# A change to a kernel

A Trainium2 kernel in raw Bass. Each change is traced through the code before it is run; then its result is given, and at the end why.

## The inputs

The reference program's inputs, by name, type and shape:

~~~text
x: float32 [4, 512, 512]
fside_BxS2xS2_0: float32 [4, 512, 512]
ctx_1024: float32 [4, 512, 256]
L0_attn_q_weight: float32 [512, 512]
L0_attn_k_weight: float32 [512, 512]
L0_attn_v_weight: float32 [512, 512]
L0_attn_o_weight: float32 [512, 512]
L0_attn_q_bias: float32 [512]
L0_attn_k_bias: float32 [512]
L0_attn_v_bias: float32 [512]
L0_attn_o_bias: float32 [512]
L0_ffn_router_w: float32 [8, 512]
L0_ffn_w1: float32 [2048, 512]
L0_ffn_b1: float32 [2048]
L0_ffn_w2: float32 [512, 2048]
L0_ffn_b2: float32 [512]
~~~

## The kernel

This version passes the check below. Parts that the changes do not touch are left out, as marked.

~~~python
from contextlib import ExitStack
import concourse.bass as bass
from concourse import mybir
F32, BF16, F16, U32 = mybir.dt.float32, mybir.dt.bfloat16, mybir.dt.float16, mybir.dt.uint32
ALU, ACT, AX = mybir.AluOpType, mybir.ActivationFunctionType, mybir.AxisListType
RMAX = bass.bass_isa.ReduceOp.max
P = 128
B, S, D = 4, 512, 512
T = B * S
NT = T // P
CT = D // P
HEADS, DH = 32, 16
CHUNK = 64
NC = T // CHUNK
GH = 4
NG = HEADS // GH
NI = B * NG
KB = S // P
# ... lines 19 to 21 left out
W_TOP, H_TOP = 2.0 ** 14, 2.0 ** 15
X_NORM = 23.0
HALVES = ((0, 0), (0, 1), (1, 0))
E, CAP, FF = 8, 128, 2048
SLOTS = E * CAP
ST = SLOTS // P
FT = FF // P
FFH = D // 2
# ... lines 30 to 39 left out
class Own:
    def __init__(self, eng, sem):
        self.eng, self.sem, self.n = eng, sem, 0
    def __call__(self, ins):
        self.n += 1
        ins.then_inc(self.sem, 1)
        self.eng.wait_ge(self.sem, self.n)
def decoder_kernel(nc, x, fside, ctxw, wq, wk, wv, wo, wt, brows, router, w1, b1, w2, b2, out):
    ctx = ExitStack()
    with ctx:
        def sb(name, shape, dt=F32):
            return ctx.enter_context(nc.sbuf_tensor(name, shape, dt))
        def sem(name):
            return ctx.enter_context(nc.semaphore(name))
        def dram(name, shape, dt=F32):
            return nc.dram_tensor(name, shape, dt, kind="Internal").ap()
        slab = [sb(f"slab{i}", [P, 8192]) for i in range(5)]
        WB = sb("WB", [P, 4, CT, D], BF16)
        X = slab[0][:, :].rearrange("p (t d) -> p t d", d=D)
# ... lines 59 to 78 left out
        CTX = slab[1][:, :].rearrange("p (g q) -> p g q", q=S)
# ... lines 80 to 87 left out
        LSTEPS = 2 * B
# ... lines 89 to 105 left out
        LH = [tiles(m, 4096, D) for m in OWN_SLAB]
# ... lines 107 to 112 left out
        WRAW1 = slab[2][:, :].rearrange("p (c f) -> p c f", c=CT)
        WRAW2 = slab[1][:, :].rearrange("p (j o) -> p j o", o=D)
        def halves(ap, n):
            return ap.bitcast(F16).rearrange("p (s n f) -> p s n f", s=2, n=n)
        W1T, W2T = halves(slab[3][:, :], CT), halves(slab[4][:, :], FT)
# ... lines 118 to 125 stand in the diff
        EARLY = NI - RING
        ROWS_A = (B - 1) * NG * GH
        WOT = sb("WOT", [P, CT, D])
        HB = sb("HB", [P, 4, D])
        SWV, SWO = sb("SWV", [P, D]), sb("SWO", [P, D])
        identf, ones = sb("identf", [P, P]), sb("ones", [P, P])
# ... lines 132 to 136 left out
        mv = sb("mv", [P, NT, 2])
        ve, rstd, half = sb("ve", [P, NT]), sb("rstd", [P, NT]), sb("half", [P, NT])
# ... lines 139 to 161 left out
        def route(*shape, dt=F32):
            n = 1
            for d in shape:
                n *= d
            words = n if dt != BF16 else n // 2
            a = wbf[:, at[0]:at[0] + words]
            at[0] += words
            if dt != F32:
                a = a.bitcast(dt)
            names = "abcd"[:len(shape)]
            return a.rearrange(f"p ({' '.join(names)}) -> p {' '.join(names)}",
                               **{k: v for k, v in zip(names[1:], shape[1:])}) if len(shape) > 1 else a
        tri, onesb = route(P, dt=BF16), route(P, dt=BF16)
        RWT = route(CT, 32)
        LG, PR = route(NT, E), route(NT, E)
        mxl = route(NT)
        TOP, IDX = route(NT, E), route(NT, E, dt=U32)
        idxf = route(2, NT)
# ... lines 180 to 193 stand in the diff
        LGT = route(S)
        assert at[0] <= 4096
        b1col = sb("b1col", [P, FT])
        fsum = small["cmax"][:, 0:3]
        fsumb = small["cmax"][:, 15:16]
        spare = small["cmax"][:, 16:17]
        ftop = small["cmax"][:, 3:6]
        froot = small["cmax"][:, 6:8]
        fbound = small["cmax"][:, 8:10]
        fw = small["cmax"][:, 10:12]
        fback1, fhid, fback2 = (small["cmax"][:, n:n + 1] for n in (12, 13, 14))
        b2row = WOT[:, 0]
        YR = WOT[:, 1:3]
        PS = ctx.enter_context(nc.psum_tensor("PS", [P, 8, 512], F32))
        WTRB = PS[:, 4:6, :].rearrange("p a b -> p (a b)").bitcast(BF16).rearrange("p (i o) -> p i o", i=CT)
        QKS = [dram(f"{n}_split", [3, NI, 2 * DH, 2, S], F16) for n in "qk"]
# ... lines 210 to 214 left out
        def bc(ap):
            return ap.unsqueeze(2).broadcast_to([P, ap.shape[1], CHUNK])
# ... lines 217 to 226 left out
        x_in = [sem(f"x_in{b}") for b in range(B)]
        w_in = [sem(f"w_in{m}") for m in range(4)]
        b_in, wt_in, dgi_ready, hot_ready, swi_ready, swi_out = (
            sem(n) for n in ("b_in", "wt_in", "dgi_ready", "hot_ready", "swi_ready", "swi_out"))
        hot_mm, dgo_ready = sem("hot_mm"), sem("dgo_ready")
        dve_own, pool_own = sem("dve_own"), sem("pool_own")
        consts = sem("consts")
        sw_ready, w_scaled, wi_ready, wb_tr, wb_out = (
            sem(n) for n in ("sw_ready", "w_scaled", "wi_ready", "wb_tr", "wb_out"))
        ve_ready, rstd_ready, rows_ready, rows_tr, rows_out = (
            sem(n) for n in ("ve_ready", "rstd_ready", "rows_ready", "rows_tr", "rows_out"))
        tm_ready, tmax_ready, qs_ready, q_dve, q_act, q_step = (
            sem(n) for n in ("tm_ready", "tmax_ready", "qs_ready", "q_dve", "q_act", "q_step"))
        cbt_ready, dg_ready, swrow_ready, cb_ready, cbp_ready, ab_ready = (
            sem(n) for n in ("cbt_ready", "dg_ready", "swrow_ready", "cb_ready", "cbp_ready", "ab_ready"))
        qk_mm, qk_scaled, qk_h, qk_l = (sem(n) for n in ("qk_mm", "qk_scaled", "qk_h", "qk_l"))
        bound_ready, bounds_ready, scale_ready, kp_ready, identh_ready = (
            sem(n) for n in ("bound_ready", "bounds_ready", "scale_ready", "kp_ready", "identh_ready"))
        split_out = [sem(f"split_out{r}") for r in range(3)]
        v_mm, v_scaled = sem("v_mm"), sem("v_scaled")
        qk_in = [sem(f"qk_in{r}") for r in range(RING)]
        s_ready, s_free, ms_ready, mt_ready, mt_copied = (
            sem(n) for n in ("s_ready", "s_free", "ms_ready", "mt_ready", "mt_copied"))
        mrow_in = [sem("mrow_in0"), sem("mrow_in1")]
        st_ready, probs, vst_ready, pv_done, cx_copied = (
            sem(n) for n in ("st_ready", "probs", "vst_ready", "pv_done", "cx_copied"))
        cx_out = [sem("cx_out0"), sem("cx_out1")]
        den_in = [sem("den_in0"), sem("den_in1")]
        rd_ready, rb_mm = sem("rd_ready"), sem("rb_mm")
        norm_done = sem("norm_done")
        o_mm, o_scaled, x1_done = (sem(n) for n in ("o_mm", "o_scaled", "x1_done"))
        lw_in = [sem(f"lw_in{n}") for n in range(4)]
        l_xabs, l_wabs, l_h2, l_max, l_maxt, l_ratio, l_root, l_roots, l_row, l_xs, l_scale, l_xscaled, l_scaled, l_xq, l_wq, l_qt, l_rowt, l_out = (
            sem("l_" + n) for n in ("xabs", "wabs", "h2", "max", "maxt", "ratio", "root", "roots", "row", "xs", "scale", "xscaled", "scaled", "xq", "wq", "qt",
                                    "rowt", "out"))
        l_wmax, l_mm, l_h, l_silu = sem("l_wmax"), sem("l_mm"), sem("l_h"), sem("l_silu")
        x2_done, x2_out, w1_in, w2_in, b12_in, rw_in = (
# ... lines 264 to 271 stand in the diff
            sem(n) for n in ("sq_ready", "b1_ready", "f_mm", "f_sum", "f_top", "f_scales", "wt_lo", "x_lo", "gelu_done", "hid_lo"))
        f1_mm, gelu_out, f2_mm, y_ready, y_out = (sem(n) for n in ("f1_mm", "gelu_out", "f2_mm", "y_ready", "y_out"))
        def steps(eng, body):
            for i in range(RING):
                body(i, i)
# ... lines 277 to 311 left out
        def _(sp):
# ... lines 313 to 315 left out
            def load_x(b):
                sp.dma_start(X[:, 4 * b:4 * b + 4], x[b].rearrange("(t p) d -> p t d", p=P)).then_inc(x_in[b], 16)
# ... lines 318 to 329 left out
            def load_qk(i, r):
                for a in range(2):
                    for m, dst in enumerate((QP, KP)):
                        src = QKS[m][:, bass.ds(i, 1), DH * a:DH * a + DH].rearrange("s i j h q -> j (s i) (h q)")
                        sp.dma_start(dst[LOW * a:LOW * a + MROW, r].rearrange("p h q -> p (h q)"),
                                     src).then_inc(qk_in[r], 16)
# ... lines 336 to 360 left out
            def send_context(i, r):
                sp.wait_ge(cx_copied, i + 1)
                g = (i - r % 2) // 2 if isinstance(i, int) else (i - r % 2) * S
                for h in range(GH):
                    p0 = 64 * (r % 2) + DH * h
                    dst = CTX[p0:p0 + DH, g] if isinstance(i, int) else slab[1][p0:p0 + DH, bass.ds((i - r % 2) * (S // 2), S)]
                    sp.dma_start(dst, CXS[32 * h:32 * h + DH, r % 2]).then_inc(cx_out[r % 2], 16)
# ... lines 368 to 385 left out
            for n in range(LSTEPS):
                if n >= 4:
                    sp.wait_ge(l_wq, n - 3)
                src = (fside, ctxw)[layer(n)][batch(n)]
                sp.dma_start(LW[chain(n)][layer(n)], src.rearrange("(o p) d -> p o d", p=P)).then_inc(lw_in[n % 4], 16)
            sp.wait_ge(l_wmax, LSTEPS)
            sp.dma_start(RWRAW[0:E], router).then_inc(rw_in, 16)
            sp.dma_start(b1col[:, :], b1.rearrange("(j p) -> p j", p=P), allow_slow_non_contiguous=True).then_inc(b12_in, 16)
            sp.dma_start(b2row, b2.unsqueeze(0).broadcast_to([P, D])).then_inc(b12_in, 16)
            sp.wait_ge(x2_done, 3)
            sp.dma_start(WRAW1, w1.rearrange("(c p) f -> p c f", p=P)).then_inc(w1_in, 16)
            for k, b in enumerate((0, 2, 1, 3)):
                sp.wait_ge(x2_done, k + 1)
                sp.dma_start(out[b].rearrange("(t p) d -> p t d", p=P), X[:, 4 * b:4 * b + 4]).then_inc(x2_out, 16)
            sp.wait_ge(logit_mm, B)
            sp.dma_start(WRAW2, w2.rearrange("(j p) o -> p j o", p=P)).then_inc(w2_in, 16)
            sp.wait_ge(y_out, 16 * ST)
        @block.gpsimd
        def _(pool):
            own = Own(pool, pool_own)
            own(nc.gpsimd.memset(identf[:, :], 0.0))
            nc.gpsimd.affine_select(out=identf[:, :], in_=identf[:, :], compare_op=ALU.not_equal, fill=1.0, base=0,
                                    pattern=[[-1, P]], channel_multiplier=1).then_inc(consts, 1)
            own(nc.gpsimd.memset(half[:, :], -0.5))
            nc.gpsimd.memset(ones[:, :], 1.0).then_inc(consts, 1)
            own(nc.gpsimd.memset(rnd[:, 0:1], ROUND))
            nc.gpsimd.memset(rnd[:, 1:2], -ROUND).then_inc(consts, 1)
            def diagonal(dst, scale, signal):
                nc.gpsimd.tensor_tensor(dst.rearrange("p (o q) -> p o q", q=P),
                                        identf[:, :].unsqueeze(1).broadcast_to([P, CT, P]),
                                        scale.unsqueeze(2).broadcast_to([P, CT, P]), ALU.mult).then_inc(signal, 1)
# ... lines 417 to 422 left out
            nc.gpsimd.affine_select(out=below[:, :], in_=below[:, :], compare_op=ALU.is_ge, fill=0.0, base=-1,
                                    pattern=[[-1, 2]], channel_multiplier=1).then_inc(consts, 1)
# ... lines 425 to 445 left out
            def body(i, r):
                wait(pool, pv_done, KB * (i - 1))
                src = slab[4][:, bass.ds(i * (KB * 64), KB * 64)].rearrange("p (k h j) -> p k h j", k=KB, h=GH)
                for k in range(KB):
                    ins = nc.gpsimd.tensor_copy(VST[:, r % 2, k, :, 0:DH], src[:, k])
                ins.then_inc(vst_ready, 1)
                if isinstance(i, int) and i in (EARLY, EARLY + 1):
                    n = 64 * (i - EARLY)
                    nc.gpsimd.tensor_copy(SPREAD.rearrange("p (r j) -> p r j", j=DH)[:, n:n + 64],
                                          identf[:, n:n + 64].unsqueeze(2).broadcast_to([P, 64, DH])).then_inc(consts, 1)
# ... lines 456 to 471 left out
            def inv_std_of(b, k):
                pool.wait_ge(ve_ready, k)
                t = slice(KB * b, KB * b + KB)
                nc.gpsimd.tensor_tensor(rstd[:, t], ve[:, t], half[:, t], ALU.pow).then_inc(rstd_ready, 1)
            inv_std_of(1, 5)
            pool.wait_ge(l_max, LSTEPS)
            pool.wait_ge(l_wmax, LSTEPS)
            own(nc.gpsimd.memset(tri[:, :], 1.0))
# ... lines 480 to 491 stand in the diff
                nc.gpsimd.tensor_tensor(froot[:, k:k + 1], froot[:, k:k + 1], half[:, 0:1], ALU.pow).then_inc(f_top, 1)
            root_of_norm(0)
            pool.wait_ge(sid_ready, 2)
            pool.wait_ge(x2_out, 16 * B)
            rows = out.rearrange("b s d -> (b s) d")
# ... lines 497 to 504 stand in the diff
                nc.gpsimd.indirect_dma_start(rows, bass.IndirectOffsetOnAxis(sid[:, t:t + 1], 0), XG[:, t], None,
                                             bounds_check=T - 1, oob_is_err=False).then_inc(y_out, 16)
        @block.vector
        def _(dve):
            own = Own(dve, dve_own)
            dve.wait_ge(consts, 1)
            own(nc.vector.tensor_copy(identb[:, :], identf[:, :]))
            def weight(m):
                dve.wait_ge(w_in[m], 16)
                own(nc.vector.tensor_reduce(wamax[:, :], WR[:, m % 2], AX.X, ALU.max, apply_absolute_value=True))
                own(nc.vector.tensor_scalar(sw[:, m], wamax[:, :], 1.0 / QMAX, 1e-9, ALU.mult, ALU.max))
                nc.vector.reciprocal(swi[:, m], sw[:, m]).then_inc(sw_ready, 1)
            def statistics(lo, hi):
                for t in range(lo, hi):
                    ins = nc.vector.bn_stats(stats[:, t], X[:, t])
                own(ins)
            def moments(lo, hi):
                for t in range(NT):
                    if lo <= t // KB % 2 < hi:
                        ins = nc.vector.bn_aggr(mv[:, t], stats[:, t])
                own(ins)
                nc.vector.tensor_scalar(by_chain(ve[:, :])[:, :, lo:hi], by_chain(mv[:, :, 1])[:, :, lo:hi], LN_EPS, None,
                                        ALU.add).then_inc(ve_ready, 1)
            def moments_of(b):
                for t in range(KB * b, KB * b + KB):
                    ins = nc.vector.bn_aggr(mv[:, t], stats[:, t])
                own(ins)
                nc.vector.tensor_scalar(ve[:, KB * b:KB * b + KB], mv[:, KB * b:KB * b + KB, 1], LN_EPS, None,
                                        ALU.add).then_inc(ve_ready, 1)
            def normal_rows(k, tiles, first=0):
                for n, t in enumerate(tiles, first):
                    if n >= 4:
                        dve.wait_ge(rows_tr, NT * (k - 1) + n - 3)
                    nc.vector.tensor_scalar(HB[:, n % 4], X[:, t], mv[:, t, 0:1], rstd[:, t:t + 1],
                                            ALU.subtract, ALU.mult).then_inc(rows_ready, 1)
            def extremes(b):
                lo, hi = b * BCN // B, (b + 1) * BCN // B
                _, v = quantised(lo, hi)
                nc.vector.tensor_reduce(small["mx"][:, lo:hi], v, AX.X, ALU.max)
                own(nc.vector.tensor_reduce(small["mn"][:, lo:hi], v, AX.X, ALU.min))
            def bound_of_scores():
                dve.wait_ge(b_in, 16)
                own(nc.vector.memset(bound[:, :], 0.0))
                own(nc.vector.tensor_reduce(bound[:, 0:2], sw[:, 0:2], AX.X, ALU.max))
# ... lines 549 to 745 left out
            def largest_of_tiles(dst, a, signal):
                own(nc.vector.tensor_tensor(a[:, 0:2], a[:, 0:2], a[:, 2:4], ALU.max))
                nc.vector.tensor_tensor(dst, a[:, 0], a[:, 1], ALU.max).then_inc(signal, 1)
# ... lines 749 to 768 left out
            def both_roots(n):
# ... lines 770 to 772 left out
                nc.vector.reciprocal(roots[:, 0, 0:ic], roots[:, 1, 0:ic]).then_inc(l_roots, 1)
# ... lines 774 to 779 left out
            def steps_of_rounding(n):
# ... lines 781 to 785 left out
                nc.vector.reciprocal(lin[c], lsc[c]).then_inc(l_scale, 1)
# ... lines 787 to 793 left out
            def finish(n):
# ... lines 795 to 798 left out
                else:
                    b = batch(n)
                    dve.wait_ge(l_h, 4 * n + 4)
                    nc.vector.tensor_tensor(X[:, 4 * b:4 * b + 4], X[:, 4 * b:4 * b + 4], LH[c], ALU.add
# ... lines 803 to 828 left out
            for n in range(LSTEPS):
# ... lines 830 to 832 left out
                steps_of_rounding(n)
                if n and n - 1 not in (2, 3):
                    finish(n - 1)
                if n + 1 < LSTEPS:
                    prepare(n + 1)
# ... lines 838 to 851 stand in the diff
            normal_rows(2, NORM2[8:12], 8)
            dve.wait_ge(rstd_ready, 6)
# ... lines 854 to 861 stand in the diff
            own(nc.vector.tensor_copy(LG, PS[:, 0].rearrange("p (t e) -> p t e", e=32)[:, :, 0:E]))
            own(nc.vector.tensor_reduce(mxl, LG, AX.X, ALU.max))
            nc.vector.tensor_tensor(LG, LG, mxl.unsqueeze(2).broadcast_to([P, NT, E]), ALU.subtract).then_inc(lg_ready, 1)
            dve.wait_ge(lg_exp, 2)
            own(nc.vector.tensor_reduce(mxl, PR, AX.X, ALU.add))
            own(nc.vector.reciprocal(wgt, mxl))
            own(nc.vector.tensor_tensor(PR, PR, wgt.unsqueeze(2).broadcast_to([P, NT, E]), ALU.mult))
# ... lines 869 to 929 stand in the diff
            own(nc.vector.reciprocal(fbound[:, 0:1], froot[:, 0:1]))
# ... lines 931 to 939 stand in the diff
                j = slice(4 * (k - 4), 4 * (k - 4) + 4)
                return WRAW2[:, j], *(W2T[:, a, j] for a in range(2))
            def low(k):
                raw, hi, lo = piece(k)
# ... lines 944 to 955 stand in the diff
                nc.vector.tensor_tensor(XGT[:, 1, :, P * t:P * t + P], PS[:, 6 + t % 2].rearrange("p (c q) -> p c q", c=CT),
                                        XGT[:, 0, :, P * t:P * t + P], ALU.subtract).then_inc(x_lo, 1)
            for t in range(ST):
                dve.wait_ge(xg_in[t], 16)
                dve.wait_ge(rows_tr, 2 * NT + t - 3)
                nc.vector.tensor_scalar(HB[:, t % 4], XG[:, t], SMETA[:, t, 2:3], SMETA[:, t, 3:4],
                                        ALU.subtract, ALU.mult).then_inc(rows_ready, 1)
                if t:
                    low_rows(t - 1)
# ... lines 965 to 971 stand in the diff
                nc.vector.scalar_tensor_tensor(HID[h][:, 1, j], HB[:, n % 4], fhid, HID[h][:, 0, j], ALU.mult,
                                               ALU.subtract).then_inc(hid_lo, 1)
                if n in (6, 8, 10, 12):
                    low(n // 2 + 1)
            for t in range(ST):
                dve.wait_ge(f2_mm, t + 1)
                own(nc.vector.scalar_tensor_tensor(YR[:, t % 2], PS[:, 4 + t % 2], fback2, b2row, ALU.mult, ALU.add))
                nc.vector.scalar_tensor_tensor(XG[:, t], YR[:, t % 2], SMETA[:, t, 1:2], XG[:, t], ALU.mult,
                                               ALU.add).then_inc(y_ready, 1)
        @block.tensor
        def _(pe):
# ... lines 983 to 993 left out
            nc.tensor.matmul(PS[:, 7, :].rearrange("p (j c) -> p j c", c=CHUNK),
                             COMB,
                             identb[0:8, 0:8].unsqueeze(2).broadcast_to([8, 8, CHUNK]), start=True,
# ... lines 997 to 999 left out
            def norm(k, count=NT, first=0):
                for t in range(first, count):
                    n = NT * (k - 1) + t
                    pe.wait_ge(rows_ready, n + 1)
                    banks = norm_banks(k)
                    if t >= banks:
                        pe.wait_ge(rows_out, n - banks + 1)
                        if k == 3:
                            pe.wait_ge(x_lo, t - 1)
                    for c in range(CT):
                        ins = nc.tensor.transpose(PS[:, norm_bank(k, t), P * c:P * c + P], HB[:, t % 4, P * c:P * c + P], identf[:, :])
                    ins.then_inc(rows_tr, 1)
# ... lines 1012 to 1019 left out
            for m in range(3):
                pe.wait_ge(dgi_ready, m + 1)
                nc.tensor.matmul(PS[:, m, :], ones[:, :], DGI[:, m], start=True, stop=True).then_inc(swi_ready, 1)
            pe.wait_ge(dg_ready, 2)
            for n in range(2):
                nc.tensor.matmul(PS[:, 4 + n, :], ones[:, :], DGS[:, n], start=True, stop=True).then_inc(swrow_ready, 1)
# ... lines 1026 to 1156 left out
            nc.tensor.matmul(PS[:, 6, :], ones[:, :], DGO, start=True, stop=True).then_inc(swi_ready, 1)
# ... lines 1158 to 1174 left out
            def turn_maxima(n):
# ... lines 1176 to 1178 left out
                for a, m, ready in ((1, LWM[c], l_wmax), (0, LXM[c], l_max)):
                    pe.wait_ge(ready, n + 1)
                    for i in range(width(n) // P):
                        ins = nc.tensor.transpose(PS[:, 4 * c + a, P * i:P * i + P], m[:, P * i:P * i + P], identf[:, :])
                ins.then_inc(l_maxt, 1)
            def in_every_row(bank, column):
                return nc.tensor.matmul(bank, column.broadcast_to([P, P]), identf[:, :], start=True, stop=True)
# ... lines 1186 to 1205 left out
            for n in range(LSTEPS):
                c, ic, more = chain(n), width(n) // P, n + 1 < LSTEPS
                pe.wait_ge(l_scale, n + 1)
                for t in range(4):
                    ins = in_every_row(PS[:, 4 * c, P * t:P * t + P], lsc[c][:, 1, t:t + 1])
# ... lines 1211 to 1234 stand in the diff
                pe.wait_ge(rows_out, NT + 4 * n + 4)
                for i in range(CT):
                    for q in range(KB):
                        ins = nc.tensor.matmul(PS[32 * q:32 * q + 32, 4 + n, 0:P], RWT[:, i], HT[:, b, i, P * q:P * q + P],
# ... lines 1239 to 1246 stand in the diff
            pe.wait_ge(lgt_ready, B)
            for b in range(B):
                ins = nc.tensor.transpose(PS[:, 0, P * b:P * b + P], LGT[:, P * b:P * b + P], identf[:, :])
            ins.then_inc(logit_tr, 1)
            pe.wait_ge(b1_ready, 1)
            pe.wait_ge(sq_ready, 2)
            nc.tensor.matmul(PS[:, 1, 1:2], ones[:, :], fsum[:, 1:2], start=True, stop=True)
# ... lines 1254 to 1273 stand in the diff
                h, j = n // FT, n % FT
                if n == 3:
                    norm(3, ST, ST // 2)
                if n == FT:
                    pe.wait_ge(x_lo, ST)
# ... lines 1279 to 1287 left out
            for k in range(ST):
# ... lines 1289 to 1293 left out
                for j in range(FT):
                    for a, b in HALVES:
                        ins = nc.tensor.matmul(PS[:, 4 + k % 2], HID[h][:, a, j, P * t:P * t + P], W2T[:, b, j],
# ... lines 1297 to 1299 left out
        def _(act):
            def weight(m):
                act.wait_ge(wb_tr, m + 1)
                nc.scalar.activation(WB[:, m], WTRB, ACT.Copy).then_inc(wb_out, 1)
            def turned_rows(n, dst, bank):
                act.wait_ge(rows_tr, n + 1)
                nc.scalar.activation(dst, PS[:, bank].rearrange("p (c q) -> p c q", c=CT), ACT.Copy).then_inc(rows_out, 1)
            def norm(k, tiles, first=0):
                for n, t in enumerate(tiles, first):
                    turned_rows(NT * (k - 1) + n, HT[:, t // 4, :, P * (t % 4):P * (t % 4) + P], norm_bank(k, n))
            def round_weight(m):
# ... lines 1311 to 1313 left out
                for o in range(CT):
                    nc.scalar.activation(WTMP[:, o], WR[:, m % 2, o], ACT.Identity, bias=rnd[:, 0:1],
                                         scale=swi[:, m, o:o + 1]).then_inc(w_scaled, 1)
# ... lines 1317 to 1320 left out
            def quantise(k):
# ... lines 1322 to 1324 left out
                for bias, scale in ((small["ind"], None), (None, small["inv"])):
                    for q in range(lo, hi):
                        part, _ = quantised(q, q + 1)
                        nc.scalar.activation(part, part, ACT.Identity, bias=bias[:, q:q + 1] if bias else rnd[:, 0:1],
                                             scale=scale[:, q:q + 1] if scale else 1.0).then_inc(q_step, 1)
# ... lines 1330 to 1334 left out
                for q in range(lo, hi):
                    part, _ = quantised(q, q + 1)
                    ins = nc.scalar.activation(QTF[:, CHUNK * q:CHUNK * q + CHUNK], part, ACT.Copy,
                                               scale=small["pws"][:, q:q + 1])
# ... lines 1339 to 1351 left out
            nc.scalar.activation(SWI, PS[:, 0:3], ACT.Copy).then_inc(swi_out, 1)
            for n, row in enumerate((SWV, SWO)):
                act.wait_ge(swrow_ready, n + 1)
                nc.scalar.activation(row[:, :], PS[:, 4 + n], ACT.Copy).then_inc(swi_out, 1)
            quantise(1)
            for u in range(NT):
# ... lines 1358 to 1360 left out
                nc.scalar.activation(SPLIT[:, u % 3, 0], XF[u % 3], ACT.Copy).then_inc(qk_h, 1)
# ... lines 1362 to 1367 left out
            def copy_context(i, r):
                act.wait_ge(pv_done, KB * i + KB)
                wait(act, cx_out[r % 2], 40 * (i - r % 2))
                nc.scalar.activation(CXS[:, r % 2], PS[:, 6, :], ACT.Copy).then_inc(cx_copied, 1)
            def body(i, r):
                for t in range(16):
# ... lines 1374 to 1377 left out
                    nc.scalar.activation(PROB[:, k, 2 * a + p], PS[:, st_bank(t), :], ACT.Exp,
                                         scale=score_scale).then_inc(probs, 1)
# ... lines 1380 to 1384 left out
            nc.scalar.activation(SWIO, PS[:, 6, :], ACT.Copy).then_inc(swi_out, 1)
            quantise(2)
            def silu(n):
                act.wait_ge(l_h, 4 * n + 4)
                gate = LH[chain(n)][:, :, 0:FFH]
                nc.scalar.activation(gate, gate, ACT.Silu).then_inc(l_silu, 1)
# ... lines 1391 to 1404 left out
            for n in range(LSTEPS):
# ... lines 1406 to 1413 left out
                for t in range(4):
                    nc.scalar.activation(LW[c][a][:, t], LW[c][a][:, t], ACT.Identity, bias=rnd[:, 0:1],
                                         scale=lin[c][:, 1, t:t + 1]).then_inc(l_scaled, 1)
# ... lines 1417 to 1419 left out
                nc.scalar.activation(ROWW[c], PS[:, 4 * c], ACT.Copy).then_inc(l_out, 1)
                xi = xin(n)
                for t in range(4):
                    nc.scalar.activation(xi[:, t], xi[:, t], ACT.Identity, bias=rnd[:, 0:1],
                                         scale=lin[c][:, 0, t:t + 1]).then_inc(l_xscaled, 1)
                act.wait_ge(l_xscaled, 4 * n + 4)
                nc.scalar.activation(LXQ[c][a], xi, ACT.Identity, bias=rnd[:, 1:2]).then_inc(l_xq, 1)
                for k, dst in ((1, LWT), (0, LXT)):
                    ps = PS[:, 4 * c + 2 * (1 - k):4 * c + 2 * (1 - k) + 2].rearrange("p a b -> p (a b)").bitcast(BF16)
                    act.wait_ge(l_qt, 2 * n + 2 - k)
                    nc.scalar.activation(dst[c][a], ps[:, 0:4 * width(n)].rearrange("p (i t) -> p i t", t=S),
                                         ACT.Copy).then_inc(l_out, 1)
            nc.scalar.activation(spare, rnd[:, 0:1], ACT.Exp, scale=0.0).then_inc(lg_exp, 1)
            norm(2, NORM2[0:8])
            act.wait_ge(w1_in, 16)
            nc.scalar.activation(slab[3][:, 0:4096], slab[2][:, 0:4096], ACT.Square, accum_out=fsum[:, 0:1]).then_inc(sq_ready, 1)
            norm(2, NORM2[8:16], 8)
            nc.scalar.activation(slab[3][:, 4096:8192], slab[2][:, 4096:8192], ACT.Square, accum_out=fsumb).then_inc(sq_ready, 1)
            act.wait_ge(lg_ready, 1)
            nc.scalar.activation(PR, LG, ACT.Exp).then_inc(lg_exp, 1)
            act.wait_ge(sq_ready, 2)
            act.wait_ge(f_scales, 1)
            for k in range(4):
                nc.scalar.activation(W1T[:, 0, :, D * k:D * k + D], WRAW1[:, :, D * k:D * k + D], ACT.Copy,
                                     scale=fw[:, 0:1]).then_inc(wt_out, 1)
            act.wait_ge(x2_done, B)
            act.wait_ge(w2_in, 16)
# ... lines 1447 to 1456 stand in the diff
            act.wait_ge(b12_in, 32)
            for n in range(2 * FT):
# ... lines 1459 to 1464 stand in the diff
                nc.scalar.activation(HB[:, n % 4], PS[:, n % 4], ACT.Gelu, bias=b1col[:, j:j + 1],
# ... lines 1466 to 1471 stand in the diff
    import numpy as _np
    import concourse.bacc as _bacc
    from concourse import mybir as _mybir
    from concourse.bass_utils import run_bass_kernel_spmd as _run
    nc = _bacc.Bacc("TRN2", target_bir_lowering=False, num_devices=1)
# ... lines 1477 to 1496 left out
~~~

## The check

Each version is built for the chip and then run in the instruction-level simulator with its race detector on. The run must end, and the outputs must be finite and agree with the reference within bounds. A version can fail by a data race, a semaphore race, a deadlock, NaN or inf, wrong values, a read of memory that it has not written, or a refusal by the build. The simulator fills memory that was never written with NaN and refuses most reads of bytes that still belong to an earlier tile.

## Change 1, to the kernel above

~~~diff
--- before.py
+++ after.py
@@ -118,8 +118,9 @@
         XG = slab[0][:, 0:4096].rearrange("p (t d) -> p t d", d=D)
         XGT = halves(slab[0][:, 4096:8192], CT)
         HID = [halves(slab[n][:, :], FT) for n in (2, 1)]
-        PLACE = slab[4][:, 0:2048].rearrange("p (t q) -> p t q", q=P)
-        TILE_META = slab[4][:, 2048:2560].rearrange("p (t h k) -> p t h k", h=ST, k=4)
+        RECORD = 11
+        PLACE = slab[4][:, 0:1024].bitcast(BF16).rearrange("p (t q) -> p t q", q=P)
+        TILE_META = slab[4][:, 2048:2048 + NT * ST * RECORD // 2].bitcast(BF16).rearrange("p (t h k) -> p t h k", h=ST, k=RECORD)
         NORM2 = [4 * b + q for b in (0, 2, 1, 3) for q in range(4)]
         SPREAD = slab[4][:, 0:DH * P]
         DENS, RECIP = slab[4][:, 2048:2560], slab[4][:, 2560:3072]
@@ -180,14 +181,18 @@
         iota8 = route(E, dt=F32)
         OH = route(2 * NT, E)
         OHB = route(2 * NT, E, dt=BF16)
-        CUMA, CUMB, TOT = route(2 * NT, E), route(2 * NT, E), route(2 * NT, E)
+        CUMA = route(2 * NT, E)
+        later = route(2, 2 * NT * E, dt=BF16)
+        same = route(E)
+        totals, rank_totals, strict = route(2, dt=BF16), route(2, dt=BF16), route(NT, dt=BF16)
         cnt, keep = route(2 * NT), route(2 * NT)
         wgt, anyk = route(NT), route(NT)
         anyb = route(NT, dt=BF16)
-        ra, rb = route(NT), route(NT)
+        left = route(NT)
         dest, row, tile = (route(NT, dt=U32) for _ in range(3))
         iotap = route(P)
-        META = route(NT, 4)
+        META = route(NT, RECORD, dt=BF16)
+        gate = route(NT)
         SMETA = route(ST, 4)
         sid, src = route(ST, dt=U32), route(ST, dt=U32)
         RWRAW = route(D)
@@ -264,8 +269,9 @@
             sem(n) for n in ("x2_done", "x2_out", "w1_in", "w2_in", "b12_in", "rw_in"))
         lgt_ready, logit_tr, wt_out, rwt_ready, logit_mm, lg_ready, lg_exp = (
             sem(n) for n in ("lgt_ready", "logit_tr", "wt_out", "rwt_ready", "logit_mm", "lg_ready", "lg_exp"))
-        oh_ready, cum_ready, any_ready, rank_ready, place_ready, slot_mm = (
-            sem(n) for n in ("oh_ready", "cum_ready", "any_ready", "rank_ready", "place_ready", "slot_mm"))
+        oh_ready, cum_ready, any_ready, rank_ready, place_ready, slot_mm, same_ready, tot_mm, tot_ready = (
+            sem(n) for n in ("oh_ready", "cum_ready", "any_ready", "rank_ready", "place_ready", "slot_mm", "same_ready",
+                             "tot_mm", "tot_ready"))
         sid_ready = sem("sid_ready")
         xg_in = [sem(f"xg_in{t}") for t in range(ST)]
         sq_ready, b1_ready, f_mm, f_sum, f_top, f_scales, wt_lo, x_lo, gelu_done, hid_lo = (
@@ -480,12 +486,26 @@
             own(nc.gpsimd.affine_select(out=tri[:, :], in_=tri[:, :], compare_op=ALU.is_ge, fill=0.0, base=0,
                                         pattern=[[1, P]], channel_multiplier=-1))
             own(nc.gpsimd.memset(onesb[:, :], 1.0))
-            own(nc.gpsimd.iota(dest, pattern=[[P, NT]], base=1, channel_multiplier=1))
+            own(nc.gpsimd.iota(dest, pattern=[[P, NT]], base=0, channel_multiplier=0))
             own(nc.gpsimd.tensor_copy(META[:, :, 0], dest))
+            own(nc.gpsimd.iota(dest, pattern=[[0, NT]], base=1, channel_multiplier=1))
+            own(nc.gpsimd.tensor_copy(META[:, :, 1], dest))
             own(nc.gpsimd.iota(src, pattern=[[1, E]], base=0, channel_multiplier=0))
             own(nc.gpsimd.tensor_copy(iota8, src))
             own(nc.gpsimd.iota(LGT[:, 0:P].bitcast(U32), pattern=[[1, P]], base=0, channel_multiplier=0))
-            nc.gpsimd.tensor_copy(iotap, LGT[:, 0:P].bitcast(U32)).then_inc(sid_ready, 1)
+            own(nc.gpsimd.tensor_copy(iotap, LGT[:, 0:P].bitcast(U32)))
+            own(nc.gpsimd.memset(strict, 1.0))
+            own(nc.gpsimd.affine_select(out=strict, in_=strict, compare_op=ALU.is_ge, fill=0.0, base=-1, pattern=[[1, NT]],
+                                        channel_multiplier=-1))
+            pool.wait_ge(same_ready, 1)
+            for h in range(2):
+                own(nc.gpsimd.tensor_copy(later[:, h].rearrange("p (t e) -> p t e", e=E),
+                                          same.unsqueeze(1).broadcast_to([P, 2 * NT, E])))
+                ins = nc.gpsimd.affine_select(out=later[:, h], in_=later[:, h], compare_op=ALU.is_ge, fill=0.0,
+                                              base=-1 - P * h, pattern=[[1, 2 * NT * E]], channel_multiplier=-1)
+                if h == 0:
+                    own(ins)
+            ins.then_inc(sid_ready, 1)
             inv_std_of(3, 6)
             def root_of_norm(k):
                 pool.wait_ge(f_sum, k + 1)
@@ -497,8 +517,7 @@
             for t in range(ST):
                 nc.gpsimd.indirect_dma_start(XG[:, t], None, rows, bass.IndirectOffsetOnAxis(src[:, t:t + 1], 0),
                                              bounds_check=T - 1, oob_is_err=False).then_inc(xg_in[t], 16)
-                if t == 0:
-                    root_of_norm(1)
+            root_of_norm(1)
             pool.wait_ge(sid_ready, 3)
             for t in range(ST):
                 pool.wait_ge(y_ready, t + 1)
@@ -838,14 +857,16 @@
                 meanwhile(n)
             dve.wait_ge(rstd_ready, 4)
             normal_rows(2, NORM2[0:4])
+            nc.vector.tensor_reduce(same, identf[:, :].rearrange("p (k e) -> p e k", e=E), AX.X, ALU.add).then_inc(same_ready, 1)
+            own(nc.vector.memset(RWT, 0.0))
+            dve.wait_ge(rwt_ready, 1)
+            nc.vector.tensor_copy(RWT[:, :, 0:E], PS[:, 3, 0:CT * E].rearrange("p (c e) -> p c e", e=E)).then_inc(rwt_ready, 1)
             statistics(KB, 2 * KB)
             moments_of(1)
-            own(nc.vector.memset(RWT, 0.0))
-            dve.wait_ge(rwt_ready, 1)
-            nc.vector.tensor_copy(RWT[:, :, 0:E], PS[:, 0, 0:CT * E].rearrange("p (c e) -> p c e", e=E)).then_inc(rwt_ready, 1)
-            normal_rows(2, NORM2[4:8], 4)
+            normal_rows(2, NORM2[4:6], 4)
             product(LSTEPS - 1)
             finish(LSTEPS - 1)
+            normal_rows(2, NORM2[6:8], 6)
             statistics(3 * KB, 4 * KB)
             moments_of(3)
             dve.wait_ge(rstd_ready, 5)
@@ -854,8 +875,16 @@
             normal_rows(2, NORM2[12:16], 12)
             dve.wait_ge(b12_in, 32)
             nc.vector.tensor_reduce(fsum[:, 1:2], b1col[:, :], AX.X, ALU.max, apply_absolute_value=True).then_inc(b1_ready, 1)
+            def parts(x, k):
+                own(nc.vector.tensor_copy(META[:, :, k], x))
+                own(nc.vector.tensor_tensor(left, x, META[:, :, k], ALU.subtract))
+                own(nc.vector.tensor_copy(META[:, :, k + 1], left))
+                own(nc.vector.tensor_tensor(META[:, :, k + 2], left, META[:, :, k + 1], ALU.subtract))
             dve.wait_ge(sid_ready, 1)
             for n, b in enumerate((0, 2, 1, 3)):
+                if n == 2:
+                    parts(mv[:, :, 0], 5)
+                    parts(rstd[:, :], 8)
                 dve.wait_ge(logit_mm, n + 1)
                 nc.vector.tensor_copy(LGT[:, P * b:P * b + P], PS[:, 4 + n, 0:P]).then_inc(lgt_ready, 1)
             dve.wait_ge(logit_tr, 1)
@@ -869,61 +898,50 @@
             for t in range(NT):
                 ins = nc.vector.max(TOP[:, t], PR[:, t])
             own(ins)
+            dve.wait_ge(f_mm, 1)
+            nc.vector.tensor_scalar(froot[:, 0:1], PS[:, 1, 0:1], 1e-30, None, ALU.max).then_inc(f_sum, 1)
             for t in range(NT):
                 ins = nc.vector.max_index(IDX[:, t], TOP[:, t], PR[:, t])
             own(ins)
+            dve.wait_ge(f_top, 1)
+            nc.vector.tensor_scalar(fw[:, 0:1], froot[:, 0:1], W_TOP, None, ALU.mult).then_inc(f_scales, 1)
             own(nc.vector.tensor_copy(idxf, IDX[:, :, 0:2].rearrange("p t k -> p k t")))
             own(nc.vector.tensor_tensor(OH, iota8.unsqueeze(1).broadcast_to([P, 2 * NT, E]),
                                         idxf.rearrange("p k t -> p (k t)").unsqueeze(2).broadcast_to([P, 2 * NT, E]),
                                         ALU.is_equal))
             nc.vector.tensor_copy(OHB, OH).then_inc(oh_ready, 1)
-            def prefix(total, a, b, count):
-                src, step = total, 1
-                while step < count:
-                    dst = a if src is not a else b
-                    own(nc.vector.tensor_copy(dst[:, 0:step], src[:, 0:step]))
-                    own(nc.vector.tensor_tensor(dst[:, step:count], src[:, step:count], src[:, 0:count - step], ALU.add))
-                    src, step = dst, 2 * step
-                return src
-            dve.wait_ge(f_mm, 1)
-            nc.vector.tensor_scalar(froot[:, 0:1], PS[:, 1, 0:1], 1e-30, None, ALU.max).then_inc(f_sum, 1)
-            dve.wait_ge(cum_ready, 2)
-            own(nc.vector.tensor_copy(TOT, PS[:, 6, 0:2 * NT * E].rearrange("p (t e) -> p t e", e=E)))
-            at_end = prefix(TOT, CUMA, CUMB, 2 * NT)
-            own(nc.vector.tensor_tensor(TOT, at_end, TOT, ALU.subtract))
-            own(nc.vector.tensor_tensor(CUMB, PS[:, 5, 0:2 * NT * E].rearrange("p (t e) -> p t e", e=E), TOT, ALU.add))
-            own(nc.vector.tensor_tensor(CUMA, CUMB, OH, ALU.mult))
+            dve.wait_ge(tot_mm, 1)
+            nc.vector.tensor_copy(totals, PS[:, 6, 0:2]).then_inc(tot_ready, 1)
+            dve.wait_ge(cum_ready, 1)
+            own(nc.vector.tensor_tensor(CUMA, PS[:, 5, 0:2 * NT * E].rearrange("p (t e) -> p t e", e=E), OH, ALU.mult))
             own(nc.vector.tensor_reduce(cnt, CUMA, AX.X, ALU.add))
             own(nc.vector.tensor_scalar(keep, cnt, float(CAP), None, ALU.is_le))
             own(nc.vector.tensor_tensor(anyk, keep[:, 0:NT], keep[:, NT:2 * NT], ALU.max))
             nc.vector.tensor_copy(anyb, anyk).then_inc(any_ready, 1)
             own(nc.vector.tensor_tensor(cnt[:, 0:NT], keep[:, 0:NT], TOP[:, :, 0], ALU.mult))
             own(nc.vector.tensor_tensor(cnt[:, NT:2 * NT], keep[:, NT:2 * NT], TOP[:, :, 1], ALU.mult))
-            own(nc.vector.tensor_tensor(META[:, :, 1], cnt[:, 0:NT], cnt[:, NT:2 * NT], ALU.add))
-            own(nc.vector.tensor_copy(META[:, :, 2], mv[:, :, 0]))
-            own(nc.vector.tensor_copy(META[:, :, 3], rstd[:, :]))
-            dve.wait_ge(f_top, 1)
-            nc.vector.tensor_scalar(fw[:, 0:1], froot[:, 0:1], W_TOP, None, ALU.mult).then_inc(f_scales, 1)
-            dve.wait_ge(rank_ready, 2)
-            own(nc.vector.tensor_copy(wgt, PS[:, 7, NT:2 * NT]))
-            at_end = prefix(wgt, ra, rb, NT)
-            own(nc.vector.tensor_tensor(wgt, at_end, wgt, ALU.subtract))
-            own(nc.vector.tensor_tensor(mxl, PS[:, 7, 0:NT], wgt, ALU.add))
-            own(nc.vector.scalar_tensor_tensor(mxl, mxl, -1.0 - 2 * SLOTS, anyk, ALU.add, ALU.mult))
+            dve.wait_ge(tot_mm, 2)
+            nc.vector.tensor_copy(rank_totals[0:NT, 0:1], PS[0:NT, 6, 8:9]).then_inc(tot_ready, 1)
+            own(nc.vector.tensor_tensor(gate, cnt[:, 0:NT], cnt[:, NT:2 * NT], ALU.add))
+            parts(gate, 2)
+            dve.wait_ge(rank_ready, 1)
+            own(nc.vector.scalar_tensor_tensor(mxl, PS[:, 7, 0:NT], -1.0 - 2 * SLOTS, anyk, ALU.add, ALU.mult))
             own(nc.vector.tensor_scalar(dest, mxl, float(2 * SLOTS), None, ALU.add))
             nc.vector.tensor_scalar(tile, dest, 7, None, ALU.logical_shift_right)
             own(nc.vector.tensor_scalar(row, dest, P - 1, None, ALU.bitwise_and))
             own(nc.vector.tensor_tensor(LG, iota8.unsqueeze(1).broadcast_to([P, NT, E]),
                                         tile.unsqueeze(2).broadcast_to([P, NT, E]), ALU.is_equal))
-            nc.vector.tensor_tensor(TILE_META, LG.unsqueeze(3).broadcast_to([P, NT, E, 4]),
-                                    META.unsqueeze(2).broadcast_to([P, NT, E, 4]), ALU.mult)
+            nc.vector.tensor_tensor(TILE_META, LG.unsqueeze(3).broadcast_to([P, NT, E, RECORD]),
+                                    META.unsqueeze(2).broadcast_to([P, NT, E, RECORD]), ALU.mult)
             for n in range(0, NT, 4):
                 nc.vector.tensor_tensor(PLACE[:, n:n + 4], iotap.unsqueeze(1).broadcast_to([P, 4, P]),
                                         row[:, n:n + 4].unsqueeze(2).broadcast_to([P, 4, P]), ALU.is_equal
                                         ).then_inc(place_ready, 1)
             dve.wait_ge(slot_mm, 1)
-            own(nc.vector.tensor_copy(SMETA, PS[:, 3, 0:4 * ST].rearrange("p (t k) -> p t k", k=4)))
+            slot = PS[:, 3, 0:RECORD * ST].rearrange("p (t k) -> p t k", k=RECORD)
+            own(nc.vector.tensor_reduce(SMETA[:, :, 0], slot[:, :, 0:2], AX.X, ALU.add))
             nc.vector.tensor_scalar(src, SMETA[:, :, 0], -1.0, 0.0, ALU.add, ALU.max).then_inc(sid_ready, 1)
+            own(nc.vector.tensor_reduce(SMETA[:, :, 1:4], slot[:, :, 2:RECORD].rearrange("p t (g k) -> p t g k", k=3), AX.X, ALU.add))
             own(nc.vector.tensor_scalar(cnt[:, 0:ST], SMETA[:, :, 0], 0.0, float(T + 1), ALU.is_equal, ALU.mult))
             nc.vector.scalar_tensor_tensor(sid, SMETA[:, :, 0], -1.0, cnt[:, 0:ST], ALU.add, ALU.add).then_inc(sid_ready, 1)
             own(nc.vector.tensor_copy(ftop[:, 0:2], PS[:, 1, 0:2]))
@@ -931,9 +949,7 @@
             own(nc.vector.tensor_scalar(fback1, fbound[:, 0:1], 1.0 / W_TOP, None, ALU.mult))
             own(nc.vector.scalar_tensor_tensor(fbound[:, 1:2], fbound[:, 0:1], X_NORM, ftop[:, 1:2], ALU.mult, ALU.add))
             own(nc.vector.reciprocal(fhid, fbound[:, 1:2]))
-            own(nc.vector.tensor_scalar(fhid, fhid, H_TOP, None, ALU.mult))
-            dve.wait_ge(f_mm, 2)
-            nc.vector.tensor_scalar(froot[:, 1:2], PS[:, 2, 0:1], 1e-30, None, ALU.max).then_inc(f_sum, 1)
+            nc.vector.tensor_scalar(fhid, fhid, H_TOP, None, ALU.mult).then_inc(f_scales, 1)
             def piece(k):
                 if k < 4:
                     return WRAW1[:, :, D * k:D * k + D], *(W1T[:, a, :, D * k:D * k + D] for a in range(2))
@@ -944,12 +960,6 @@
                 dve.wait_ge(wt_out, k + 1)
                 nc.vector.scalar_tensor_tensor(lo, raw, fw[:, k // 4:k // 4 + 1], hi, ALU.mult, ALU.subtract).then_inc(wt_lo, 1)
             low(0)
-            dve.wait_ge(f_top, 2)
-            own(nc.vector.tensor_scalar(fw[:, 1:2], froot[:, 1:2], W_TOP, None, ALU.mult))
-            own(nc.vector.reciprocal(fback2, froot[:, 1:2]))
-            nc.vector.scalar_tensor_tensor(fback2, fback2, 1.0 / (W_TOP * H_TOP), fbound[:, 1:2], ALU.mult,
-                                           ALU.mult).then_inc(f_scales, 1)
-            dve.wait_ge(f_scales, 2)
             low(1)
             def low_rows(t):
                 dve.wait_ge(rows_out, 2 * NT + t + 1)
@@ -965,7 +975,15 @@
                 if t == 4:
                     low(2)
                     low(3)
+                    dve.wait_ge(f_mm, 2)
+                    nc.vector.tensor_scalar(froot[:, 1:2], PS[:, 4, 0:1], 1e-30, None, ALU.max).then_inc(f_sum, 1)
             low_rows(ST - 1)
+            dve.wait_ge(f_top, 2)
+            own(nc.vector.tensor_scalar(fw[:, 1:2], froot[:, 1:2], W_TOP, None, ALU.mult))
+            own(nc.vector.reciprocal(fback2, froot[:, 1:2]))
+            nc.vector.scalar_tensor_tensor(fback2, fback2, 1.0 / (W_TOP * H_TOP), fbound[:, 1:2], ALU.mult,
+                                           ALU.mult).then_inc(f_scales, 1)
+            dve.wait_ge(f_scales, 3)
             for n in range(2 * FT):
                 h, j = n // FT, n % FT
                 dve.wait_ge(gelu_out, n + 1)
@@ -1211,24 +1229,25 @@
                 ins.then_inc(l_rowt, 1)
                 if more:
                     turn_maxima(n + 1)
+                if not more:
+                    pe.wait_ge(rw_in, 16)
+                    for i in range(CT):
+                        ins = nc.tensor.transpose(PS[:, 3, E * i:E * i + E], RWRAW[0:E, P * i:P * i + P], identf[0:E, 0:E])
+                    ins.then_inc(rwt_ready, 1)
                 turn(n, 1)
                 if more:
                     spread_roots(n + 1)
+                else:
+                    norm(2, 2)
                 turn(n, 0)
-                if not more:
-                    pe.wait_ge(rw_in, 16)
-                    for i in range(CT):
-                        ins = nc.tensor.transpose(PS[:, 0, E * i:E * i + E], RWRAW[0:E, P * i:P * i + P], identf[0:E, 0:E])
-                    ins.then_inc(rwt_ready, 1)
-                    pe.wait_ge(rwt_ready, 2)
-                    norm(2, 4)
                 pe.wait_ge(l_out, 3 * n + 3)
                 for t in range(4):
                     for i in range(ic):
                         ins = nc.tensor.matmul(PS[:, 4 * c + (2, 3, 0, 1)[t]], LXT[c][layer(n)][:, i, P * t:P * t + P],
                                                LWT[c][layer(n)][:, i], start=i == 0, stop=i == ic - 1)
                     ins.then_inc(l_mm, 1)
-            norm(2, 8, 4)
+            pe.wait_ge(rwt_ready, 2)
+            norm(2, 8, 2)
             pe.wait_ge(l_h, 8 * B)
             def logits(n):
                 b = (0, 2, 1, 3)[n]
@@ -1239,8 +1258,8 @@
                                                start=i == 0, stop=i == CT - 1, tile_position=(0, 32 * q))
                 ins.then_inc(logit_mm, 1)
             logits(0)
+            logits(1)
             norm(2, 12, 8)
-            logits(1)
             norm(2, 16, 12)
             logits(2)
             logits(3)
@@ -1254,20 +1273,30 @@
             nc.tensor.matmul(PS[:, 1, 0:1], ones[:, :], fsum[:, 0:1], start=True, stop=False)
             nc.tensor.matmul(PS[:, 1, 0:1], ones[:, :], fsumb, start=False, stop=True).then_inc(f_mm, 1)
             pe.wait_ge(oh_ready, 1)
-            for a, m in enumerate((tri, onesb)):
-                nc.tensor.matmul(PS[:, 5 + a, 0:2 * NT * E], m[:, :], OHB.rearrange("p t e -> p (t e)"), start=True,
-                                 stop=True).then_inc(cum_ready, 1)
+            pairs_of = OHB.rearrange("p t e -> p (t e)")
+            for h in range(2):
+                ins = nc.tensor.matmul(PS[:, 6, h:h + 1], pairs_of[:, P * h:P * h + P], onesb[:, 0:1], start=True, stop=True)
+            ins.then_inc(tot_mm, 1)
+            nc.tensor.matmul(PS[:, 5, 0:2 * NT * E], tri[:, :], pairs_of, start=True, stop=False)
+            pe.wait_ge(tot_ready, 1)
+            for h in range(2):
+                ins = nc.tensor.matmul(PS[:, 5, 0:2 * NT * E], totals[:, h:h + 1].broadcast_to([P, P]), later[:, h], start=False,
+                                       stop=h == 1)
+            ins.then_inc(cum_ready, 1)
             pe.wait_ge(any_ready, 1)
-            for a, m in enumerate((tri, onesb)):
-                nc.tensor.matmul(PS[:, 7, NT * a:NT * a + NT], m[:, :], anyb, start=True, stop=True).then_inc(rank_ready, 1)
+            nc.tensor.matmul(PS[0:NT, 6, 8:9], anyb, onesb[:, 0:1], start=True, stop=True).then_inc(tot_mm, 1)
+            nc.tensor.matmul(PS[:, 7, 0:NT], tri[:, :], anyb, start=True, stop=False)
+            pe.wait_ge(tot_ready, 2)
+            nc.tensor.matmul(PS[:, 7, 0:NT], rank_totals[0:NT, 0:1].broadcast_to([NT, P]), strict[0:NT], start=False,
+                             stop=True).then_inc(rank_ready, 1)
             for t in range(NT):
                 if t % 4 == 0:
                     pe.wait_ge(place_ready, t // 4 + 1)
-                ins = nc.tensor.matmul(PS[:, 3, 0:4 * ST], PLACE[:, t], TILE_META[:, t].rearrange("p h k -> p (h k)"),
+                ins = nc.tensor.matmul(PS[:, 3, 0:RECORD * ST], PLACE[:, t], TILE_META[:, t].rearrange("p h k -> p (h k)"),
                                        start=t == 0, stop=t == NT - 1)
             ins.then_inc(slot_mm, 1)
             pe.wait_ge(sq_ready, 3)
-            nc.tensor.matmul(PS[:, 2, 0:1], ones[:, :], fsum[:, 2:3], start=True, stop=True).then_inc(f_mm, 1)
+            nc.tensor.matmul(PS[:, 4, 0:1], ones[:, :], fsum[:, 2:3], start=True, stop=True).then_inc(f_mm, 1)
             norm(3, ST // 2)
             pe.wait_ge(x_lo, ST // 2)
             for n in range(2 * FT):
@@ -1447,10 +1476,6 @@
             nc.scalar.activation(slab[4][:, 4096:8192].bitcast(BF16), slab[1][:, :], ACT.Square,
                                  accum_out=fsum[:, 2:3]).then_inc(sq_ready, 1)
             act.wait_ge(sq_ready, 3)
-            act.wait_ge(f_scales, 2)
-            for k in range(4):
-                nc.scalar.activation(W2T[:, 0, 4 * k:4 * k + 4], WRAW2[:, 4 * k:4 * k + 4], ACT.Copy,
-                                     scale=fw[:, 1:2]).then_inc(wt_out, 1)
             act.wait_ge(x2_out, 16 * B)
             for t in range(ST):
                 turned_rows(2 * NT + t, XGT[:, 0, :, P * t:P * t + P], norm_bank(3, t))
@@ -1459,6 +1484,7 @@
                 h, j = n // FT, n % FT
                 if j == 0:
                     act.wait_ge(wt_lo, 4 * h + 4)
+                    act.wait_ge(f_scales, 2)
                 act.wait_ge(f1_mm, n + 1)
                 if n >= 4:
                     act.wait_ge(hid_lo, n - 3)
@@ -1466,6 +1492,11 @@
                                      scale=fback1).then_inc(gelu_done, 1)
                 act.wait_ge(gelu_done, n + 1)
                 nc.scalar.activation(HID[h][:, 0, j], HB[:, n % 4], ACT.Copy, scale=fhid).then_inc(gelu_out, 1)
+                if n in (1, 3, 5, 7):
+                    k = n // 2
+                    act.wait_ge(f_scales, 3)
+                    nc.scalar.activation(W2T[:, 0, 4 * k:4 * k + 4], WRAW2[:, 4 * k:4 * k + 4], ACT.Copy,
+                                         scale=fw[:, 1:2]).then_inc(wt_out, 1)
 _INS = ["x", "fside_BxS2xS2_0", "ctx_1024", "L0_attn_q_weight", "L0_attn_k_weight", "L0_attn_v_weight",
         "L0_attn_o_weight", "weights_turned", "bias_rows", "L0_ffn_router_w", "L0_ffn_w1", "L0_ffn_b1", "L0_ffn_w2", "L0_ffn_b2"]
 def kernel(**inputs):
~~~

### Trace

1. Hunks in order.
- Layout: RECORD=11. PLACE is bf16 in slab4 words 0..1023; TILE_META is bf16 from word 2048.
- Route region: CUMB, TOT, ra, rb go; later, same, totals, rank_totals, strict, left, gate come; META is bf16 [16,11].
- Semaphores: same_ready, tot_mm, tot_ready.
- Pool: META columns 0 and 1, strict, later; root_of_norm(1) moves behind all gathers.
- DVE: same, the RWT copy from bank 3, normal_rows split 4:6 and 6:8, parts(), prefix() replaced by PE sums, f_scales now three counts, second root late.
- PE: router transposes to bank 3 and earlier, norm(2,2) between turns, logits(1) earlier, new matmuls in banks 5, 6, 7, norm-of-W2 sum in bank 4.
- ACT: W2T copies move into the GELU loop.

2. Space. Words up to OHB: 64+64+128+128+128+16+128+128+32+8+256+128 = 1208. Then CUMA 256, later 256, same 8, totals 1, rank_totals 1, strict 8 give 1738. The rest (cnt, keep, wgt, anyk, anyb, left, dest/row/tile, iotap, META 88, gate, SMETA, sid/src, RWRAW, LGT) ends at 3210, under `assert at[0] <= 4096`. TILE_META takes 16*8*11/2 = 704 words, 2048..2751. The Square scratch starts at 4096, so there is no overlap.

3. Does `later` hold the right mask? `same` sums identf[p, 8k+e] over k, which is 1 where p%8==e. The select keeps m - p - 1 - 128h >= 0. So row q=p+128h has 1 at m>q with the same expert. PS[:,6,h] holds the column sums of pair block h. The accumulation adds totals of earlier pair columns to `tri`'s inclusive count, which equals the old exclusive prefix. Totals are at most 128, exact in bf16.

4. Rank sum: `anyb` as the stationary operand gives 16 rows in PS[0:16,6,8:9]. strict is 1 where t>p, K=16, so PS[:,7,0:16] gets the exclusive prefix. Counts are again at most 128.

5. PSUM flags. In bank 6 two start=True columns are each complete groups; the second clears bits, not data. The third write there comes after any_ready, which follows DVE's read of totals. Banks 5 and 7 each open one group with start=True and add with start=False, with no other start in that bank between. DVE reads bank 6 while PE writes only 5 or 7. As the Trainium skill's PSUM page states, collisions go by bank and quadrant, so these do not meet.

6. Ordering of totals: PE tot_mm=1, DVE waits 1, writes totals, tot_ready=1, PE waits 1. Second round: tot_mm=2, tot_ready=2. DVE increments come in that order, and PE issues each before waiting on the answer. No cycle. PE reads `later` and `strict`; Pool's last select increments sid_ready to 1 after owned steps, DVE waits 1 before oh_ready and tot_ready, and PE waits on those. Closed.

7. Pool and DVE around same_ready. Pool first does `inv_std_of(1, 5)`, needing ve_ready 5 from moments_of(1). DVE issues same before moments_of(1) and waits on Pool next at rstd_ready 5, which Pool gives before same_ready's wait. Rstd 6 needs Pool past same_ready, already signalled. No cycle.

8. Records. META 0 is 128t (up to 1920 = 15*128, exact in bf16), META 1 is p+1 (up to 128). Column sum is token+1, as before; empty slots give 0. parts() writes k, k+1, k+2 with `own` at each dependency; three bf16 pieces cover a 24-bit mantissa. Gate 2..4, mean 5..7, rstd 8..10 match the groups of three over 2:11 into SMETA 1:4. LG is 0 or 1, so products are exact. Columns 5..10 are written after rstd_ready 6 and sid_ready 1. PE's output width is 88, within a bank.

9. Does norm(2,2) stall before turn(7,0)? It waits rows_ready for two rows from normal_rows(2, NORM2[0:4]), which DVE issues before product(7). DVE's rows 4 and 5 wait rows_tr 17 and 18; norm(2,2) brings it to 18. Row 6 would wait 19, and it now follows product(7) and finish(7). PE's norm(2,8,2) follows the last matmuls. The waits mesh. The body of meanwhile is left out.

10. Bank 3 for the router. Chain 0's product of step 6 used banks 0..3. PE transposes after l_scale 8; DVE's product(6) must precede finish(6), and finish(6) stands after steps_of_rounding(7), so product(6) sits either in the three left-out lines or elsewhere unseen. finish waits on l_h for that step, which fits the product being first. The printed lines show no overlap. norm(2,8,2), which may reach bank 3, is behind `pe.wait_ge(rwt_ready, 2)`. Chain 1 uses banks 4..7.

11. logits(1) needs rows_out 24: rows 0..7, turned by ACT in norm(2, NORM2[0:8]), transposed by norm(2,2) and norm(2,8,2). Bank 5 was drained by `pe.wait_ge(l_h, 8 * B)`.

12. f_scales: 1 is fw0, 2 is fhid, 3 is fback2 and fw1, all from DVE. ACT waits 1 for W1T, 2 before the first HID scale, 3 before W2T. DVE's third follows low_rows(7), needing ACT to turn row 7; ACT does this before its GELU loop. PE issues norm(3,8,4) at n=3, with GELU results needed only for bank reuse at n>=4. f_mm 2 precedes norm(3,4) on PE, so DVE's wait at t==4 clears. Pool's root_of_norm(1) waits f_sum 2; the gathers before it are issued and xg_in needs nothing more from Pool.

13. W2T timing: ACT gives wt_out 5..8 after n=1,3,5,7. DVE's low(4..7) come at n=6,8,10,12, needing gelu_out 7,9,11,13; all are reachable with hid_lo only four behind. HID[1] lies on WRAW2's slab1, and its first write at n=16 waits wt_lo 8. W2T covers PLACE and TILE_META; f_scales 3 follows slot_mm, so PE has read them.

14. Bank 4 at f_mm 2: logits there were copied before. norm(3) uses 6 and 7, f1 uses 0..3. DVE's read at t==4 precedes hid_lo increments and the f2 products. This explains the move from bank 2, which f1's n=2 could otherwise reach before DVE had read it.

15. Weighing: no fault was reached. The riskiest new access is the router transpose into bank 3 during step 7, closed towards later rows by `pe.wait_ge(rwt_ready, 2)` and towards step 6 only through lines left out. Next is W2T written inside the GELU loop, closed by `act.wait_ge(f_scales, 3)` and `act.wait_ge(wt_lo, 4 * h + 4)`. The forecast is a pass.

Verdict before the run: it passes the check (chance of passing: 82 in 100).

### Result

The version passed the check. It also gave the right result on a Trainium2 chip.

## Why change 1 passed

A near version failed with a data race:

~~~text
PsumBankConflict: PSUM bank conflict (core 0): PE WRITE(PS) and the earlier DVE READ(PS) both use PSUM bank 2, partitions 0-31, and nothing orders them: the earlier instruction is DVE instruction #1021 and engine PE is only synchronized with DVE instructions through #1018.
Prior Instruction I-2494 : DVE TensorScalarPtr wait:S[f_mm]>=2 out=[dt.float32@cmax_set+7:[[128, 128], [1, 1]]] in=[dt.float32@PS_set+1024:[[4096, 128], [1, 1]], 0.000000000000000000000000000001] op0=AluOpType.max reverse0=False op1=AluOpType.bypass reverse1=False apply_transpose=False is_tensor_scalar_addr=False is_scalar_tensor_tensor=False is_tensor_tensor_scan=False negate_second_output=False  update:S[f_sum]++1
[cut]
~~~

From that version to this one:

~~~diff
--- before.py
+++ after.py
@@ -977,5 +977,5 @@
                     low(3)
                     dve.wait_ge(f_mm, 2)
-                    nc.vector.tensor_scalar(froot[:, 1:2], PS[:, 2, 0:1], 1e-30, None, ALU.max).then_inc(f_sum, 1)
+                    nc.vector.tensor_scalar(froot[:, 1:2], PS[:, 4, 0:1], 1e-30, None, ALU.max).then_inc(f_sum, 1)
             low_rows(ST - 1)
             dve.wait_ge(f_top, 2)
@@ -1297,5 +1297,5 @@
             ins.then_inc(slot_mm, 1)
             pe.wait_ge(sq_ready, 3)
-            nc.tensor.matmul(PS[:, 2, 0:1], ones[:, :], fsum[:, 2:3], start=True, stop=True).then_inc(f_mm, 1)
+            nc.tensor.matmul(PS[:, 4, 0:1], ones[:, :], fsum[:, 2:3], start=True, stop=True).then_inc(f_mm, 1)
             norm(3, ST // 2)
             pe.wait_ge(x_lo, ST // 2)
~~~

The change delays DVE's read of the W2 square sum until `t == 4`, behind `low(2)` and `low(3)`. By then `low_rows(3)` has given x_lo 4, the value for which PE waits before the first FFN products. Those fill `PS[:, n % 4]` in turn, as ACT's GELU reads show, so n=2 writes bank 2.

The near version kept the sum in `PS[:, 2, 0:1]`. Its message has PE writing bank 2 against that DVE read, #1021, with PE synchronized only through #1018. The message does not name the PE instruction; the n=2 product is likely, and #1018 is likely `low_rows(3)`.

This version has the sum in `PS[:, 4, 0:1]`, on both engines. The FFN's first products use banks 0 to 3, and `low_rows` reads 6 and 7. Bank 4 is next written by the second products, after PE passes `pe.wait_ge(x_lo, ST)`; x_lo 8 comes from `low_rows(7)`, later than the read on DVE's queue. On the earlier side, `pe.wait_ge(lgt_ready, B)` covers the logits' read of bank 4.

The rule, from the message and the Trainium skill's PSUM page: two engines must be ordered per bank and quadrant, whatever the address.

The trace in hindsight. The forecast was right. Step 14 decided it: it places the sum in bank 4, sees the products in 0 to 3, and says that "f1's n=2 could otherwise reach" bank 2 first, which fits the near version's message, though the printed part does not name the PE instruction. It did not quote `pe.wait_ge(x_lo, ST)`, a wait that orders the second products.

The recount gives 3210 words, rows_tr 17, 18 and 19, rows_out 24 and wt_lo 8.

Step 10 rested on left-out lines for chain 0's products in bank 3; the pass settles that for the simulator and the chip result agrees. Steps 9 and 12 rested partly on left-out bodies too. Step 15 ranked bank 3 as riskiest, ahead of the sum's bank.

To carry over. When a DVE read of a PSUM result is moved later in its queue, find PE's next write to that bank and check that PE has waited, directly or through another engine, for the read's own increment or that of a later DVE compute instruction or drain; an increment before it, such as x_lo 4 here, does not cover the read.
